# A change to a kernel

A Trainium2 kernel in raw Bass. Each change is traced through the code before it is run; then its result is given, and at the end why.

## The inputs

The reference program's inputs, by name, type and shape:

~~~text
L0_attn_x: float32 [8, 512, 128]
L0_attn_ln_gamma: float32 [128]
L0_attn_ln_beta: float32 [128]
L0_attn_W_in: float32 [128, 512]
L0_attn_conv_w: float32 [256, 1, 4]
L0_attn_conv_b: float32 [256]
L0_attn_A_log: float32 [16]
L0_attn_B_mat: float32 [16, 256]
L0_attn_C_mat: float32 [256, 16]
L0_attn_D_vec: float32 [256]
L0_attn_Wd: float32 [256, 256]
L0_attn_bd: float32 [256]
L0_attn_W_out: float32 [256, 128]
L0_ffn_router_w: float32 [128, 8]
L0_ffn_router_b: float32 [8]
L0_ffn_expert_w: float32 [8, 128, 128]
L0_ffn_expert_b: float32 [8, 128]
L1_attn_w_Q: float32 [128, 128]
L1_attn_w_K: float32 [128, 128]
L1_attn_w_V: float32 [128, 128]
L1_ffn_ew: float32 [6, 3]
L1_ffn_act_w: float32 [6]
L1_ffn_We: float32 [20, 128, 128]
L1_ffn_be: float32 [20, 128]
L1_ffn_Wq: float32 [6, 128, 128]
L1_ffn_Wk: float32 [6, 128, 128]
L1_ffn_Wv: float32 [6, 128, 128]
L1_ffn_Wo: float32 [6, 128, 128]
L1_ffn_ln_g: float32 [128]
L1_ffn_ln_b: float32 [128]
~~~

## The kernel

This version passes the check below. Parts that the changes do not touch are left out, as marked.

~~~python
from contextlib import ExitStack
import concourse.bass as bass
from concourse import mybir
F32 = mybir.dt.float32
BF16 = mybir.dt.bfloat16
ACT = mybir.ActivationFunctionType
ALU = mybir.AluOpType
AX = mybir.AxisListType
P = 128
NB = 8
L = 512
D = 128
# ... lines 13 to 18 left out
NODES = 6
# ... lines 20 to 29 left out
PKC = len(PK) * P + 3 + 4
WA = 3 * P + 2
WN = WA + 2 * P + 1
def need(e, sem, value):
    if isinstance(value, int) and value <= 0:
        return
    e.wait_ge(sem, value)
def build(nc, a):
    f = lambda name, shape: nc.dram_tensor(name, shape, F32).ap()
    w_d = f("w_d", (NODES, P, WN))
    dB_d = f("dB_d", (NB, NS, 2, L))
    hs_d = f("hs_d", (NB, NS, L))
    x2T_d, x2_d, x3_d = f("x2T_d", (NB, P, L)), f("x2_d", (NB, P, NT * D)), f("x3_d", (NB, P, NT * D))
    nodes_d = f("nodes_d", ((NODES + 1) * NB, P, L))
    with ExitStack() as ctx:
        def sb(name, shape, dt=F32):
            return ctx.enter_context(nc.sbuf_tensor(name, shape, dt))
        def sem(name):
            return ctx.enter_context(nc.semaphore(name))
        bank_x = ctx.enter_context(nc.psum_tensor("bank_x", [P, 2, 1024], F32))
        bank_s = ctx.enter_context(nc.psum_tensor("bank_s", [P, 2, 512], F32))
        bank_o = ctx.enter_context(nc.psum_tensor("bank_o", [P, 512], F32))
# ... lines 52 to 87 left out
        st_qk = [cut(WA + 2 * L) for _ in range(2)]
# ... lines 89 to 126 left out
        hn = cutw(L)
        hT = cutw(L)
# ... lines 129 to 134 left out
        db = cutw(2 * L).rearrange("p (t n) -> p t n", t=2)
        hs = cutw(L)
# ... lines 137 to 151 left out
        pk_sb = at[:, 0:NODES * PKC].rearrange("p (c n) -> p c n", c=NODES)
        po_sb = at[:, NODES * PKC:NODES * (PKC + WN)].rearrange("p (c n) -> p c n", c=NODES)
        bv_sb = at[:, NODES * (PKC + WN):NODES * (PKC + WN + 1)]
# ... lines 155 to 164 left out
        S = {}
# ... lines 166 to 168 left out
        def before(e, name, b, n=1):
# ... lines 170 to 177 left out
        names("a_", "x", "mv", "rs", "rs_link", "hn", "hT_ps", "hT_ev", "win_ps", "xs_ev", "tg", "g_ev", "yh", "th", "xs", "z_ps", "z_ev",
              "ab", "ln", "sp", "mb_ps", "mb_ev", "dB_out", "link", "link2")
        names("r_", "A", "bx", "dA", "hs", "in", "out")
        names("b_", "x", "hs", "c_ps", "y", "yo_ps", "mv", "rs", "rs_link", "x1", "xT_ps", "xT_ev", "lg_ps", "lg", "ex", "mg", "mgT_ps",
# ... lines 182 to 190 left out
        UC, U = 2 * NB, 2 * NB + NODES * NB
# ... lines 192 to 200 left out
        def at_(c, q, r):
# ... lines 202 to 204 left out
            if isinstance(q, int):
# ... lines 206 to 208 left out
            x.c, x.un = c, x.u - UC
            x.b = 2 * x.q + x.r // 2
            x.half = x.r % 2
            x.turn = x.q - QC * c.node
            return x
        def only(x, node):
            return x if x is not None and x.c.node == node else None
        def units(e, body):
            for r in range(RING):
                body(kc, 0, r)
            with e.Fori(1, QC - 1) as it:
                for r in range(RING):
                    body(kc, it, r)
            for q in (QC - 1, QC):
                for r in range(RING):
                    body(None, q, r)
            with e.Fori(QC + 1, QU - 1) as it:
                for r in range(RING):
                    body(kn, it, r)
            for r in range(RING):
                body(kn, QU - 1, r)
        def stacked(x):
            n = 16 * 2 * len(x.c.terms) * (x.turn + 1)
            return n + 16 * 2 * len(kc.terms) * QC if x.c.node else n
        def loaded(x, n_node, n_first=1):
            n = 2 * x.turn + x.r // 2 + 1
            return 16 * (n_node * n + n_first * 2 * QC) if x.c.node else 16 * n_first * n
        def led(c, q, r, k, i):
            for j in range(2):
                if i < 2:
                    yield (at_(c, q, r), 1, 12 + 2 * i + j) if k == 0 else (at_(c, q, r + 1), 0, 12 + 2 * i + j)
                else:
                    yield at_(c, q, r + 1), k, 2 * (i - 2) + j
        def paced(x, node, first):
            return node if x.c.node else first
        def led_group(c, q, r, k):
            return (at_(c, q, r), 1) if k == 0 else (at_(c, q, r + 1), 0)
        def staged(e, body, depth):
            for b in range(depth - 1):
                body(b)
            with e.Fori(depth - 1, NB) as it:
                body(it)
            for b in range(NB, NB + depth - 1):
                body(b)
        def batch(b):
            return not isinstance(b, int) or 0 <= b < NB
        @block.sync
        def _(sp):
            first_weights = ((cv[:, :, :], a["cv"]), (gb[:, :], a["gb"]), (w_in[:, :], a["w_in"]), (wd[:, :, :], a["wd"]),
                             (bmt[:, :, :], a["bmt"]), (w_out[:, :, :], a["w_out"]), (alog[:, :], a["alog"]))
            other_weights = ((cmt[:, :], a["cmt"]), (rw[:, :], a["rw"]), (rb[:, :], a["rb"]), (xw[:, :], a["xw"]), (xb[:, :], a["xb"]),
                             (wc[:, 0:2, :], a["wckq"]), (wc[:, 2, :], a["wcv"]), (lngb[:, 0, :], a["lng"]), (lngb[:, 1, :], a["lnb"]))
            assert (len(first_weights), len(other_weights)) == (N_W, N_W2)
            def weights(group, done):
                for dst, src in group:
                    sp.dma_start(dst, src).then_inc(done, 16)
            def row(t, i):
                return t[bass.ds(i, 1)].rearrange("o p n -> (o p) n")
            def when(*waits):
                for x, v in waits:
                    need(sp, x, v)
                    if not isinstance(v, int):
                        sp.sem_inc(passed, 1)
            def tokens(t, i):
                return t[bass.ds(i, 1)].rearrange("o (t p) d -> p (o t) d", p=P)
            def body(b):
                if batch(b):
                    when((S["a_hn"], b + 1))
                    sp.dma_start(xt, tokens(a["x"], b)).then_inc(S["a_x"], 16)
                if isinstance(b, int) and b == 0:
                    weights(first_weights, s_w)
                if isinstance(b, int) and b == 1:
                    weights(other_weights, s_w2)
                    sp.dma_start(pk_sb, a["pk"].rearrange("c p n -> p c n")).then_inc(S["p_in"], 16)
                b = b - 3
                if batch(b):
                    when((S["a_mb_ev"], b + 2))
                    for t, first in ((0, COL), (1, 0)):
                        sp.dma_start(dB_d[bass.ds(b, 1)][:, :, t, :].rearrange("o n l -> (o n) l"),
                                     dbx[first:first + NS, :]).then_inc(S["a_dB_out"], 16)
# ... lines 289 to 296 stand in the diff
            def body(b):
                if batch(b):
# ... lines 299 to 304 stand in the diff
                    sp.dma_start(row(x2_d, b), x2w).then_inc(S["b_out"], 16)
                    when((S["b_x2T_ev"], b + 2))
                    sp.dma_start(row(x2T_d, b), x2Tw).then_inc(S["b_outT"], 16)
            staged(sp, body, 3)
            sp.wait_ge(S["b_out"], 16 * NB + 1)
            sp.wait_ge(S["b_outT"], 16 * NB + 1)
            sp.wait_ge(S["p_out"], 16)
            sp.wait_ge(S["c_ones"], 3)
            def load_qk(x):
                if x is None:
                    return
                t, done = st_qk[x.half], S[f"c_qk{x.half}"]
                when((S["c_kh_ps"], x.u - 1), *[(S["c_qh_ps"], x.un - 1)] * x.c.node)
                if x.c.node:
                    when((S["c_store"], 16 * (x.un + 1)))
                    sp.dma_start(t[:, 0:WA], row(w_d, x.un // NB)[:, 0:WA]).then_inc(done, 16)
                    sp.dma_start(t[:, WA:WA + L], row(nodes_d, x.un)).then_inc(done, 16)
                    sp.dma_start(t[:, WA + L:WA + 2 * L], row(nodes_d, (x.un // 40) * NB + x.un % NB)).then_inc(done, 16)
                else:
                    sp.dma_start(t[:, WA:WA + L], row(x2T_d, x.u // 2)).then_inc(done, 16)
            def load_v(x):
                if x is None:
                    return
                t, done = st_v[x.half], S[f"c_v{x.half}"]
                when((S["c_v_ev"], x.u - 1))
                if x.c.node:
                    when((S["c_store"], 16 * (x.un + 1)))
                    sp.dma_start(t[:, 0:P], row(w_d, x.un // NB)[:, WA:WA + P]).then_inc(done, 16)
                    sp.dma_start(t[:, P:P + L], row(nodes_d, ((x.un // NB + 1) // 2) * NB + x.un % NB)).then_inc(done, 16)
                else:
                    sp.dma_start(t[:, P:P + L], row(x2T_d, x.u // 2)).then_inc(done, 16)
            def load_o(x):
                x = only(x, True)
                if x is None:
                    return
                when((S["c_wo_ev"], x.un - 1))
                sp.dma_start(st_o[x.half], row(w_d, x.un // NB)[:, WA + P:WN]).then_inc(S[f"c_o{x.half}"], 16)
            def stack(x):
                if x is None:
                    return
                n = x.c.np_
                done = S[f"c_stk{x.r}"]
                k_parts, q_parts = (kp_, qp) if x.c.node else (kp_[0:n], kp_[n:2 * n])
                when((S["c_ex"], 16 * (x.u - RING + 1)), (S["c_sp"], 2 * x.u + 1))
                for i, (_, part) in enumerate(x.c.terms):
                    sp.dma_start(kst[i * x.c.hd:(i + 1) * x.c.hd, x.r, :, :], k_parts[0:n, part, :]).then_inc(done, 16)
                when((S["c_sp"], 2 * x.u + 2))
                for i, (part, _) in enumerate(x.c.terms):
                    sp.dma_start(qst[i * x.c.hd:(i + 1) * x.c.hd, x.r, :, :], q_parts[0:n, part, :]).then_inc(done, 16)
            def store(x):
                x = only(x, True)
                if x is None:
                    return
                when((S["c_store"], 16 * (NB + x.un)), (S["c_wo_ev"], x.un + 1))
                sp.dma_start(row(nodes_d, x.un + NB), no_sb).then_inc(S["c_store"], 16)
            def store_x3(x):
                x = only(x, False)
                if x is None or not x.half:
                    return
                when((S["c_store"], 16 * x.b), (S["c_x3T_ev"], x.b + 1))
                sp.dma_start(row(nodes_d, x.b), no_sb).then_inc(S["c_store"], 16)
                sp.dma_start(row(x3_d, x.b), x3s).then_inc(S["c_x3out"], 16)
            def load_x2(x):
                x = only(x, False)
                if x is None or not x.half:
                    return
                when((S["c_x3"], x.b))
                sp.dma_start(x2s, row(x2_d, x.b)).then_inc(S["c_x2in"], 16)
            load_qk(at_(kc, 0, 0))
            load_qk(at_(kc, 0, 1))
            load_v(at_(kc, 0, 0))
            stack(at_(kc, 0, 0))
            load_v(at_(kc, 0, 1))
            load_qk(at_(kc, 0, 2))
            stack(at_(kc, 0, 1))
            load_qk(at_(kc, 0, 3))
            stack(at_(kc, 0, 2))
            def body(c, q, r):
                load_qk(at_(c, q, r + 4))
                load_v(at_(c, q, r + 2))
# ... lines 385 to 391 left out
            sp.wait_ge(S["c_store"], 16 * (NB + NODES * NB))
            sp.wait_ge(S["c_x3out"], 16 * NB)
            def body(b):
                if batch(b):
                    when((S["f_tT_ps"], b + 1))
                    sp.dma_start(no_sb, row(nodes_d, b + NODES * NB)).then_inc(S["f_n_in"], 16)
# ... lines 398 to 406 left out
            sp.wait_ge(S["f_out"], 16 * NB + 1)
        @block.gpsimd
        def _(pool):
# ... lines 410 to 425 left out
            def rstd(mv_, t0, t1, eps, ready, link, done):
                pool.wait_ge(*ready)
                pool.tensor_tensor(t0, mv_[:, :, 1], eps, ALU.add).then_inc(link[0], 1)
                pool.wait_ge(*link)
                pool.tensor_tensor(t1, t0, half[:, :], ALU.pow).then_inc(done, 1)
            with pool.Fori(0, NB) as b:
# ... lines 432 to 439 left out
            pool.wait_ge(S["b_x2T_ev"], NB + 1)
            pool.wait_ge(S["b_out"], 16 * NB + 1)
            pool.wait_ge(S["b_outT"], 16 * NB + 1)
# ... lines 443 to 489 left out
        def _(act):
# ... lines 491 to 494 left out
            def body(b):
# ... lines 496 to 504 left out
                if batch(b0):
                    now(act, "a_hT_ps", b0)
                    before(act, "a_win_ps", b0)
                    act.activation(hT, bank_m[:, :], ACT.Identity, bias=gb[:, 1:2], scale=gb[:, 0:1]).then_inc(S["a_hT_ev"], 1)
# ... lines 509 to 518 left out
                if batch(b2):
                    now(act, "a_mb_ps", b2)
                    before(act, "a_dB_out", b2, 32)
                    act.activation(dbx[0:NS, :], bank_o[0:NS, :], ACT.Copy)
                    act.activation(dbx[COL:COL + NS, :], bank_o[COL:COL + NS, :], ACT.Copy).then_inc(S["a_mb_ev"], 1)
            staged(act, body, 3)
            act.wait_ge(S["r_in"], 16)
            act.wait_ge(S["r_A"], 2)
            act.activation(hn, db[:, 0, :], ACT.Exp, scale=aneg[:, 1:2]).then_inc(S["r_dA"], 1)
# ... lines 528 to 533 left out
            def body(b):
                b1, b2 = b - 1, b - 2
                if batch(b1):
                    now(act, "b_xT_ps", b1)
                    before(act, "b_e_ps", b1, NT)
                    act.activation(hT, bank_m[:, :], ACT.Copy).then_inc(S["b_xT_ev"], 1)
# ... lines 540 to 563 left out
            def ev_kh(x):
# ... lines 565 to 567 left out
                if x.c.node:
                    need(act, S["c_sp"], 2 * x.u - 1)
                    act.activation(kf, bank_m[:, :], ACT.Identity, bias=st_qk[x.half][:, 3 * P + 1:WA]).then_inc(S["c_kf_ev"], 1)
# ... lines 571 to 596 left out
            def ev_pv(x, k):
# ... lines 598 to 602 left out
                act.activation(ot_sb, bank_o[:, :], ACT.Copy).then_inc(S["c_pv_ev"], 1)
# ... lines 604 to 624 left out
                               ACT.Exp, scale=x.c.scale).then_inc(S["c_ex"], 1)
            ev_kh(at_(kc, 0, 0))
            ev_v(at_(kc, 0, 0))
            ev_kh(at_(kc, 0, 1))
            ev_m(at_(kc, 0, 0), 0)
            ev_kh(at_(kc, 0, 2))
            def body(c, q, r):
                x, last, ahead = at_(c, q, r), at_(c, q, r - 1), at_(c, q, r + 3)
                for k in range(2):
                    for i in range(8):
                        exp(x, k, i)
                        if i == paced(x, 1, 3):
                            ev_pv(*((last, 1) if k == 0 else (x, 0)))
                        if i == paced(x, 5, 4):
                            ev_m(*led_group(c, q, r, k))
                        if k == 0:
                            if i == paced(x, 2, 7):
                                ev_v(at_(c, q, r + 1))
                            if i == 6:
                                ev_cT(last)
                        else:
                            if i == 2:
                                ev_qT(ahead)
                                ev_kh(only(ahead, False))
                            if i == 6:
                                ev_kh(only(ahead, True))
                            if i == 7:
                                ev_qh(ahead)
                                ev_x3T(last)
            units(act, body)
            end = at_(kn, QU - 1, RING - 1)
            ev_pv(end, 1)
            ev_cT(end)
            with act.Fori(0, NB) as b:
                now(act, "f_tT_ps", b)
                before(act, "f_nm", b)
                act.activation(ctxT, bank_m[:, :], ACT.Copy).then_inc(S["f_tT_ev"], 1)
        @block.tensor
        def _(pe):
            pe.wait_ge(s_id, 4)
            pe.wait_ge(s_w, 16 * N_W)
            xs_at = lambda b, h: xs_all[:, bass.ds((b * NH + h) * L, L)]
            def body(b):
                b0, b1, b2 = b, b - 1, b - 2
                if batch(b0):
                    now(pe, "a_hn", b0)
                    before(pe, "a_hT_ev", b0)
                    for t in range(NT):
                        mm = pe.transpose(bank_m[:, t * P:(t + 1) * P], hn[:, t * P:(t + 1) * P], ident[:, :])
                    mm.then_inc(S["a_hT_ps"], 1)
                    now(pe, "a_hT_ev", b0)
                    before(pe, "a_xs_ev", b0)
                    before(pe, "a_g_ev", b0)
                    for j in range(2 * NH):
                        mm = pe.matmul(sec(bank_x[:, j // NH, :], j % NH), w_in[:, j * P:(j + 1) * P], hT, start=True, stop=True)
                    mm.then_inc(S["a_win_ps"], 1)
                if batch(b2):
                    now(pe, "a_sp", b2)
                    before(pe, "a_mb_ev", b2)
                    for k in range(NH):
                        pe.matmul(bank_o[COL:COL + NS, :], mean_w[:, :], rl[:, k, :], start=(k == 0), stop=(k == NH - 1))
                        mm = pe.matmul(bank_o[0:NS, :], bmt[:, k, :], xs_at(b2, k), start=(k == 0), stop=(k == NH - 1))
                    mm.then_inc(S["a_mb_ps"], 1)
                if batch(b1):
                    now(pe, "a_xs", b1)
                    before(pe, "a_z_ev", b1, NH)
                    for h in range(NH):
                        for k in range(NH):
                            mm = pe.matmul(bank_s[:, h, :], wd[:, k, h * P:(h + 1) * P], xs_at(b1, k),
                                           start=(k == 0), stop=(k == NH - 1))
                    mm.then_inc(S["a_z_ps"], 1)
            staged(pe, body, 3)
            pe.wait_ge(S["p_in"], 16)
            pe.wait_ge(s_w2, 16 * N_W2)
            pe.wait_ge(S["a_g_ev"], NB + 1)
            pe.wait_ge(S["a_z_ev"], NH * NB + 1)
            for c in range(NODES):
                pe.matmul(bx0[:, c * P:(c + 1) * P], wv(c, "WeKT"), wv(c, "WkP"), start=True, stop=True)
                pe.matmul(bx1[:, c * P:(c + 1) * P], wv(c, "WeVT"), wv(c, "Wv"), start=True, stop=True)
                pe.matmul(bank_s[:, 0, c:c + 1], wv(c, "WkP"), vec(c, 1), start=True, stop=True)
                mm = pe.matmul(bank_s[:, 0, NODES + c:NODES + c + 1], wv(c, "Wv"), vec(c, 2), start=True, stop=True)
            mm.then_inc(S["p_mm"], 1)
            pe.wait_ge(S["p_ev"], 1)
            for c in range(NODES):
                mm = pe.matmul(bank_s[:, 1, c:c + 1], po_sb[:, c, WA + P:WA + 2 * P], bv_sb[:, c:c + 1], start=True, stop=True)
            mm.then_inc(S["p_mm"], 1)
            def experts(b, t):
                need(pe, S["b_sc"], NT * b + t)
                for j in range(2):
                    mm = pe.matmul(sec(bank_x[:, t % 2, :], j), hT[:, t * P:(t + 1) * P], xw[:, j * 512:(j + 1) * 512],
                                   start=True, stop=True)
                mm.then_inc(S["b_e_ps"], 1)
            def states(b, h):
                pe.matmul(bank_s[:, h, :], cmt[:, h * P:(h + 1) * P], hsb, start=True, stop=True).then_inc(S["b_c_ps"], 1)
            def body(b):
                b0, b1, b2 = b, b - 1, b - 2
                if batch(b1):
                    now(pe, "b_x1", b1)
                    need(pe, S["b_x2T_ev"], b1)
                    for t in range(NT):
                        mm = pe.transpose(bank_m[:, t * P:(t + 1) * P], hn[:, t * P:(t + 1) * P], ident[:, :])
                    mm.then_inc(S["b_xT_ps"], 1)
                if batch(b0):
                    now(pe, "b_hs", b0, 16)
                    before(pe, "b_y", b0)
                    need(pe, S["b_acc"], b0)
                    states(b0, 0)
                if batch(b1):
                    now(pe, "b_xT_ev", b1)
                    for t in range(NT):
                        mm = pe.matmul(bank_m[:, t * NE:(t + 1) * NE], hT[:, t * P:(t + 1) * P], rw[:, :], start=True, stop=True)
                    mm.then_inc(S["b_lg_ps"], 1)
                if batch(b0):
                    states(b0, 1)
                if batch(b1):
                    experts(b1, 0)
                    experts(b1, 1)
                if batch(b0):
                    now(pe, "b_y", b0)
                    before(pe, "b_mv", b0)
                    for t in range(NT):
                        for k in range(NH):
                            mm = pe.matmul(bank_o[:, t * P:(t + 1) * P], yh[:, k, t * P:(t + 1) * P], woh[:, k, :],
                                           start=(k == 0), stop=(k == NH - 1))
                    mm.then_inc(S["b_yo_ps"], 1)
                if batch(b1):
                    now(pe, "b_mg", b1)
                    for t in range(NT):
                        mm = pe.transpose(bank_m[0:NE, t * P:(t + 1) * P], lgm[:, t, :], ident[:, :])
                    mm.then_inc(S["b_mgT_ps"], 1)
                    experts(b1, 2)
                    now(pe, "b_mgT_ev", b1)
                    for t in range(NT):
                        mm = pe.matmul(bank_s[:, 0, t * P:(t + 1) * P], mgT[:, t * P:(t + 1) * P], xb[:, :], start=True, stop=True)
                    mm.then_inc(S["b_yb_ps"], 1)
                    experts(b1, 3)
                if batch(b2):
                    now(pe, "b_x2", b2)
                    before(pe, "b_x2T_ev", b2)
                    for t in range(NT):
                        mm = pe.transpose(bank_m[:, t * P:(t + 1) * P], x2w[:, t * P:(t + 1) * P], ident[:, :])
                    mm.then_inc(S["b_x2T_ps"], 1)
            staged(pe, body, 3)
            reader = [None]
            def misc(sem_, value):
                if reader[0] is not None:
                    need(pe, *reader[0])
                reader[0] = (sem_, value)
            def proj_q(x):
                x = only(x, True)
                if x is None:
                    return
                t = st_qk[x.half]
                need(pe, S[f"c_qk{x.half}"], loaded(x, kn.loads_qk))
                misc(S["c_q_ev"], x.un + 1)
                pe.matmul(bank_m[:, :], t[:, 0:P], t[:, WA:WA + L], start=True, stop=True).then_inc(S["c_qT_ps"], 1)
            def proj_kh(x):
                if x is None:
                    return
                t = st_qk[x.half]
                need(pe, S[f"c_qk{x.half}"], loaded(x, kn.loads_qk))
                misc(S["c_kf_ev"], x.u + 1)
                w, src = (t[:, 2 * P:3 * P], t[:, WA + L:WA + 2 * L]) if x.c.node else (wc[:, x.half, :], t[:, WA:WA + L])
                pe.matmul(bank_m[:, :], w, src, start=True, stop=True).then_inc(S["c_kh_ps"], 1)
            def proj_qh(x):
                x = only(x, True)
                if x is None:
                    return
# ... lines 793 to 805 left out
            def scores(x, k, n):
# ... lines 807 to 813 left out
                pe.matmul(bank_s[:, n % 2, :], qst[0:x.c.R, x.r, h, t * P:(t + 1) * P], kst[0:x.c.R, x.r, h, :],
# ... lines 815 to 833 left out
            def output(x, k, kp, step, steps):
# ... lines 835 to 843 left out
                for h in range(GH):
                    mm = pe.matmul(bank_o[COL * h:COL * (h + 1), cols], vaug[x.half][:, 2 * kp + j, GH * k + h, :],
# ... lines 846 to 885 left out
            pe.wait_ge(S["b_x2T_ev"], NB + 1)
# ... lines 887 to 897 left out
            def body(c, q, r):
                x, last, ahead = at_(c, q, r), at_(c, q, r - 1), at_(c, q, r + 3)
                in_loop = not isinstance(q, int)
# ... lines 901 to 940 left out
            with pe.Fori(0, NB) as b:
# ... lines 942 to 944 left out
                    mm = pe.transpose(bank_m[:, t * P:(t + 1) * P], no_sb[:, t * P:(t + 1) * P], ident[:, :])
                mm.then_inc(S["f_tT_ps"], 1)
        @block.vector
        def _(dve):
            dve.wait_ge(s_w, 16 * N_W)
            dve.wait_ge(s_c, 5 + NE)
            dve.tensor_scalar(cvh[:, :, :], cv[:, :, 0:KC + 1], 0.5, None, ALU.mult).then_inc(s_c, 1)
            dve.tensor_scalar(woh[:, :, :], w_out[:, :, :], 0.5, None, ALU.mult).then_inc(s_c, 1)
            def stats(src, st_, mv_, link, base, done):
                for t in range(NT):
                    dve.bn_stats(st_[:, t, :], src[:, t * D:(t + 1) * D]).then_inc(link, 1)
                need(dve, link, base + NT)
                dve.sem_inc(passed, 1)
                for t in range(NT):
                    i = dve.bn_aggr(mv_[:, t, :], st_[:, t, :])
                i.then_inc(done, 1)
            def normalise(dst, src, mv_, rs_, done):
                for t in range(NT):
                    i = dve.tensor_scalar(dst[:, t * D:(t + 1) * D], src[:, t * D:(t + 1) * D], mv_[:, t, 0:1], rs_[:, t:t + 1],
                                          ALU.subtract, ALU.mult)
                i.then_inc(done, 1)
            class Links:
                def __init__(self, name, per, b):
                    self.sem, self.per, self.b, self.n = S[name], per, b, 0
                def count(self, ins):
                    self.n += 1
                    assert self.n <= self.per
                    return ins.then_inc(self.sem, 1)
                def base(self):
                    return self.per * self.b + 1 + self.n
                def wait(self, back=0):
                    dve.wait_ge(self.sem, self.base() - back)
            xtf = xt.rearrange("p t d -> p (t d)")
            halves = lambda t, b: t[:, bass.ds(b * NH * L, NH * L)]
            flat = lambda t: t.rearrange("p h n -> p (h n)")
            dve.wait_ge(s_c, 5 + NE + 2)
            def body(b):
                b0, b1, b2 = b, b - 1, b - 2
                if batch(b0):
                    now(dve, "a_x", b0, 16)
                    before(dve, "a_hn", b0)
                    stats(xtf, sta, mva, S["a_link"], NT * b0 + 1, S["a_mv"])
                if batch(b1):
                    now(dve, "a_xs_ev", b1)
                    before(dve, "a_xs", b1)
                    v = Links("a_link2", NH * KC - 1, b1)
                    taps(v, range(0, 2))
                if batch(b0):
                    now(dve, "a_rs", b0)
                    before(dve, "a_hT_ps", b0)
                    normalise(hn, xtf, mva, rsa, S["a_hn"])
                if batch(b1):
                    taps(v, range(2, KC))
                if batch(b2):
                    now(dve, "a_ln", b2)
                    dve.scalar_tensor_tensor(rl, rl, 0.0, ab, ALU.max, ALU.add).then_inc(S["a_sp"], 1)
                if batch(b1):
                    now(dve, "a_th", b1)
                    now(dve, "a_yh", b1)
                    dve.scalar_tensor_tensor(halves(xs_all, b1), flat(tg), 1.0, flat(yh), ALU.add, ALU.mult).then_inc(S["a_xs"], 1)
                if batch(b0):
                    now(dve, "a_tg", b0)
                    dve.scalar_tensor_tensor(halves(sg_all, b0), flat(tg), 1.0, bx1, ALU.add, ALU.mult).then_inc(S["a_g_ev"], 1)
                if batch(b1):
                    now(dve, "a_z_ps", b1)
                    before(dve, "a_mb_ps", b1)
                    for h in range(NH):
                        dve.tensor_scalar(rl[:, h, :], bank_s[:, h, :], cv[:, h, KC + 2:KC + 3], None, ALU.add).then_inc(S["a_z_ev"], 1)
            def taps(v, js):
                for j in js:
                    for h in range(NH):
                        if j == 0:
                            i = dve.tensor_scalar(yh[:, h, :], cbuf[:, h, KC:KC + L], cvh[:, h, KC - 1:KC], cvh[:, h, KC:KC + 1],
                                                  ALU.mult, ALU.add)
                        else:
                            v.wait(1)
                            i = dve.scalar_tensor_tensor(yh[:, h, :], cbuf[:, h, KC - j:KC - j + L],
                                                         cvh[:, h, KC - 1 - j:KC - j], yh[:, h, :], ALU.mult, ALU.add)
                        if (j, h) == (KC - 1, NH - 1):
                            i.then_inc(S["a_yh"], 1)
# ... lines 1025 to 1030 stand in the diff
                po = po_sb[:, c, :]
                dve.tensor_scalar(po[:, 0:P], wv(c, "WeQ"), vec(c, 3), None, ALU.mult)
                dve.tensor_copy(po[:, P:2 * P], wv(c, "WqP"))
                dve.tensor_scalar(po[:, 2 * P:3 * P], bx0[:, c * P:(c + 1) * P], vec(c, 4), None, ALU.mult)
                dve.tensor_scalar(po[:, 3 * P:3 * P + 1], vec(c, 0), vec(c, 3), None, ALU.mult)
                dve.tensor_scalar(po[:, 3 * P + 1:WA], bank_s[:, 0, c:c + 1], vec(c, 4), None, ALU.mult)
                dve.tensor_scalar(po[:, WA:WA + P], bx1[:, c * P:(c + 1) * P], vec(c, 5), None, ALU.mult)
# ... lines 1038 to 1050 stand in the diff
                if batch(b1):
                    now(dve, "b_lg_ps", b1)
                    B.count(dve.tensor_tensor(lg, bank_m[:, 0:NT * NE].rearrange("p (t e) -> p t e", t=NT),
                                              rb[:, :].unsqueeze(1).broadcast_to([P, NT, NE]), ALU.add))
                    B.wait()
                    B.count(dve.tensor_reduce(mx, lg, AX.X, ALU.max))
                    B.wait()
                    dve.tensor_scalar(nmx, mx, -1.0, None, ALU.mult).then_inc(S["b_lg"], 1)
                    before(dve, "b_mgT_ps", b1)
                    before(dve, "b_sc", b1, NT)
                    B.count(dve.tensor_tensor(lgm, lg, mx.unsqueeze(2).broadcast_to([P, NT, NE]), ALU.is_equal))
                if batch(b0):
                    for h in range(NH):
                        now(dve, "b_c_ps", b0, 2, h + 1)
                        A.count(dve.scalar_tensor_tensor(yh[:, h, :], xs_all[:, bass.ds((b0 * NH + h) * L, L)], cv[:, h, KC + 1:KC + 2],
                                                         bank_s[:, h, :], ALU.mult, ALU.add))
                if batch(b1):
                    B.wait()
                    B.count(dve.tensor_tensor(lgm, lgm, rank[:, :].unsqueeze(1).broadcast_to([P, NT, NE]), ALU.mult))
                if batch(b0):
                    A.wait()
                    dve.tensor_tensor(flat(yh), flat(yh), halves(sg_all, b0), ALU.mult).then_inc(S["b_y"], 1)
                if batch(b1):
                    B.wait()
                    B.count(dve.tensor_reduce(fm, lgm, AX.X, ALU.max))
                    B.wait()
                    B.count(dve.tensor_tensor(lgm, lgm, fm.unsqueeze(2).broadcast_to([P, NT, NE]), ALU.is_equal))
                    now(dve, "b_ex", b1, NT)
                    B.count(dve.reciprocal(mx, sm))
                    B.wait()
                    dve.tensor_tensor(lgm, lgm, mx.unsqueeze(2).broadcast_to([P, NT, NE]), ALU.mult).then_inc(S["b_mg"], 1)
                if batch(b2):
                    now(dve, "b_rs2", b2)
                    before(dve, "b_x2T_ps", b2)
                    before(dve, "b_out", b2, 16)
                    normalise(x2w, tg[:, 1, :], mvb, rsb, S["b_x2"])
                if batch(b0):
                    now(dve, "b_x", b0, 16)
                    now(dve, "b_yo_ps", b0)
                    before(dve, "b_x1", b0)
                    A.count(dve.scalar_tensor_tensor(tg[:, 0, :], xtf, 2.0, bank_o[:, :], ALU.mult, ALU.add))
                    A.wait()
                    stats(tg[:, 0, :], sta, mva, A.sem, A.base(), S["b_mv"])
                if batch(b1):
                    for t in range(2):
                        expert_sum(b1, t)
                    now(dve, "b_yb_ps", b1)
                    before(dve, "b_x2", b1)
                    dve.tensor_tensor(tg[:, 1, :], bank_s[:, 0, :], hn, ALU.add).then_inc(S["b_acc"], 1)
                if batch(b0):
                    now(dve, "b_rs", b0)
                    before(dve, "b_xT_ps", b0)
                    before(dve, "b_acc", b0)
                    normalise(hn, tg[:, 0, :], mva, rsa, S["b_x1"])
                if batch(b1):
                    for t in range(2, NT):
                        expert_sum(b1, t)
                    now(dve, "b_red", b1, NT)
                    now(dve, "b_acc", b1)
                    B.count(dve.tensor_tensor(tg[:, 1, :], tg[:, 1, :], esum, ALU.add))
                    B.wait()
                    stats(tg[:, 1, :], sta, mvb, B.sem, B.base(), S["b_mv2"])
            def expert_sum(b, t):
                now(dve, "b_sc", b, NT, t + 1)
                dve.tensor_reduce(esum[:, t * D:(t + 1) * D], scaled[t % 2].rearrange("p e d -> p d e"), AX.X, ALU.add).then_inc(S["b_red"], 1)
            staged(dve, body, 3)
            def reduce(x, k, n):
                if x is None:
                    return
                need(dve, S["c_s_ps"], 16 * (2 * x.u + k) + n + 1)
                dve.tensor_reduce(nm[:, k, n:n + 1], bank_s[:, n % 2, :], AX.X, ALU.max, negate=True).then_inc(S["c_red"], 1)
            def parts(x, k, step):
                if x is None:
                    return
                G = 2 * x.u + k
                if step == 0:
                    need(dve, S["c_red"], 16 * G + 16)
                    need(dve, S["c_mT_ps"], G)
                    dve.tensor_copy(mp[:, 0:16], nm[:, k, :]).then_inc(S["c_link"], 1)
                else:
# ... lines 1131 to 1138 left out
            def divide(x, k, step):
# ... lines 1140 to 1152 left out
                dve.tensor_tensor(dst.rearrange("p t (h m) -> p t h m", h=GH), o4[:, :, :, 0:x.c.hd],
                                  rec.unsqueeze(3).broadcast_to([P, NT, GH, x.c.hd]), ALU.mult).then_inc(S["c_ot_ev"], 1)
            def node_out(x):
# ... lines 1156 to 1159 left out
                need(dve, S["c_store"], 16 * (NB + x.un))
                dve.scalar_tensor_tensor(no_sb, bank_m[:, :], st_o[x.half][:, P:P + 1], q_sb[x.r], ALU.add, ALU.add).then_inc(S["c_wo_ev"], 1)
            def residual(x, step):
# ... lines 1163 to 1165 left out
                if step == 0:
                    need(dve, S["c_x2in"], 16 * x.b + 16)
                    need(dve, S["c_ot_ev"], 4 * x.b + 4)
                    dve.tensor_tensor(ctx_sb, ctx_sb, x2s, ALU.add).then_inc(S["c_xlink"], 1)
# ... lines 1170 to 1208 left out
            def body(b):
# ... lines 1210 to 1214 left out
                if batch(b1):
# ... lines 1216 to 1220 left out
                    v.count(dve.tensor_tensor(c3, c3, g0, ALU.mult))
                    v.wait()
                    v.count(dve.tensor_tensor(c3, c3, b0_, ALU.add))
                    v.wait()
                    now(dve, "f_x3_in", b1, 16)
                    dve.tensor_tensor(ctx_sb, ctx_sb, x2s, ALU.add).then_inc(S["f_z"], 1)
# ... lines 1227 to 1232 left out
def kernel(**inputs):
# ... lines 1234 to 1249 left out
    for c in range(NODES):
# ... lines 1251 to 1257 left out
    arrays = {
        "x": i["L0_attn_x"], "cv": cv, "gb": np.stack([i["L0_attn_ln_gamma"], i["L0_attn_ln_beta"]], 1),
        "alog": np.tile(i["L0_attn_A_log"], NB)[:, None], "w_in": i["L0_attn_W_in"], "wd": blocks(i["L0_attn_Wd"]),
# ... lines 1261 to 1269 left out
    a["out"] = nc.dram_tensor("out_x", (NB, L, D), F32, kind="ExternalOutput").ap()
# ... lines 1271 to 1273 left out
~~~

## The check

Each version is built for the chip and then run in the instruction-level simulator with its race detector on. The run must end, and the outputs must be finite and agree with the reference within bounds. A version can fail by a data race, a semaphore race, a deadlock, NaN or inf, wrong values, a read of memory that it has not written, or a refusal by the build. The simulator fills memory that was never written with NaN and refuses most reads of bytes that still belong to an earlier tile.

## Change 1, to the kernel above

~~~diff
--- before.py
+++ after.py
@@ -289,8 +289,6 @@
             staged(sp, body, 4)
             sp.wait_ge(S["a_dB_out"], 32 * NB + 1)
             sp.dma_start(db, dB_d.rearrange("b n t l -> (b n) t l")).then_inc(S["r_in"], 16)
-            sp.wait_ge(S["p_ev"], 2)
-            sp.dma_start(w_d.rearrange("c p n -> p c n"), po_sb).then_inc(S["p_out"], 16)
             sp.wait_ge(S["r_hs"], 1)
             sp.dma_start(hs_d.rearrange("b n l -> (b n) l"), hs).then_inc(S["r_out"], 16)
             sp.wait_ge(S["r_out"], 16)
@@ -299,6 +297,9 @@
                     when((S["b_mv"], b + 1), (S["b_c_ps"], 2 * b + 1))
                     sp.dma_start(xt, tokens(a["x"], b)).then_inc(S["b_x"], 16)
                     sp.dma_start(hsb, row(hs_d, b)).then_inc(S["b_hs"], 16)
+                if isinstance(b, int) and b == 0:
+                    sp.wait_ge(S["p_ev"], 2)
+                    sp.dma_start(w_d.rearrange("c p n -> p c n"), po_sb).then_inc(S["p_out"], 16)
                 b = b - 2
                 if batch(b):
                     when((S["b_x2"], b + 2))
@@ -1025,6 +1026,11 @@
                         else:
                             v.count(i)
             staged(dve, body, 3)
+            dve.wait_ge(S["r_in"], 16)
+            dve.tensor_tensor(hT, db[:, 1, :], db[:, 0, :], ALU.mult).then_inc(S["r_bx"], 1)
+            dve.wait_ge(S["r_dA"], 1)
+            dve.wait_ge(S["r_bx"], 1)
+            dve.tensor_tensor_scan(hs, hn, hT, 0.0, ALU.mult, ALU.add).then_inc(S["r_hs"], 1)
             dve.wait_ge(S["p_mm"], 1)
             dve.wait_ge(s_w2, 16 * N_W2)
             for c in range(NODES):
@@ -1038,13 +1044,8 @@
                 dve.tensor_scalar(bv_sb[:, c:c + 1], bank_s[:, 0, NODES + c:NODES + c + 1], vec(c, 5), None, ALU.mult)
                 i = dve.tensor_scalar(po[:, WA + P:WA + 2 * P], wv(c, "Wo"), vec(c, 6), None, ALU.mult)
             i.then_inc(S["p_ev"], 1)
-            dve.wait_ge(S["r_in"], 16)
-            dve.tensor_tensor(hT, db[:, 1, :], db[:, 0, :], ALU.mult).then_inc(S["r_bx"], 1)
             dve.wait_ge(S["p_mm"], 2)
             dve.tensor_copy(po_sb[:, :, WN - 1], bank_s[:, 1, 0:NODES]).then_inc(S["p_ev"], 1)
-            dve.wait_ge(S["r_dA"], 1)
-            dve.wait_ge(S["r_bx"], 1)
-            dve.tensor_tensor_scan(hs, hn, hT, 0.0, ALU.mult, ALU.add).then_inc(S["r_hs"], 1)
             def body(b):
                 b0, b1, b2 = b, b - 1, b - 2
                 A, B = Links("b_link", 2 + 1 + NT, b0), Links("b_link2", 7 + 1 + NT, b1)
~~~

### Trace

1. Hunks in order.
 - SP, after the a phase: removes the wait on `p_ev` 2 and the `w_d` store from `po_sb`.
 - SP, b-phase `body`: at int `b == 0`, after the loads into `xt` and `hsb`, inserts that wait and store (`p_out`).
 - DVE, after `staged`: the `r_in` wait, the `hT` product (`r_bx`), the `r_dA` wait and the scan into `hs` (`r_hs`) now precede the `p_mm` 1 wait.
 - DVE, after the node products: the same lines removed. What remains is wait `p_mm` 2, then the copy from `bank_s[:, 1, 0:NODES]` into `po_sb`, `p_ev`.

2. SP store placement. `staged(sp, body, 3)` runs `body(0)` and `body(1)` as ints, a Fori from 2 to 8, then `body(8)` and `body(9)`. The test stands before `b = b - 2`, so the store issues once, at the first body. `p_out` still reaches 16 before `sp.wait_ge(S["p_out"], 16)`, which precedes any `row(w_d, ...)` load. That count closes.

3. Does the new order deadlock? DVE needs `r_in`: SP issues it after `a_dB_out` reaches 32·8+1, which follows ACT's copies and PE's last a-phase matmuls. None of these needs the DVE node products. `r_dA` needs `r_in` and `r_A` 2; the producer of `r_A` is left out. PE reaches `p_mm` 1 from `p_in`, `s_w2`, `a_g_ev` and `a_z_ev`, all supplied earlier. Then DVE gives `p_ev` 1, PE gives `p_mm` 2, DVE gives `p_ev` 2, and SP proceeds. SP issues `b_hs` before it waits for `p_ev` 2, and DVE waits for no SP event in between. The printed lines contain no cycle.

4. May `hT` be overwritten earlier, now that the `p_mm` 1 wait comes later? The last reader is PE's `w_in` matmul at b0 = 7. PE's `a_mb_ps` for b2 = 7 is issued two trips later, and the Trainium skill, on the tensor engine, says MATMULs complete in program order. That increment leads through `a_mb_ev`, `a_dB_out` and `r_in` to DVE. Closed by `dve.wait_ge(S["r_in"], 16)`. The scan's operands are guarded: `hn` by `r_dA`, `hT` by the kept wait on `r_bx`.

5. `bank_s[:, 0, :]` and `bank_x`: can PE's b phase overwrite them under the node products? DVE's reads of `bx0`, `bx1` and `bank_s[:, 0, ...]` all come before the `p_ev` 1 increment on the last product. PE executes `pe.wait_ge(S["p_ev"], 1)` before its second group and before the b phase. Those reads are protected.

6. `bank_s[:, 1, :]`: what keeps PE off it until the copy `dve.tensor_copy(po_sb[:, :, WN - 1], bank_s[:, 1, 0:NODES])` ends? That read begins after `p_mm` 2 and signals only `p_ev` 2. PE never waits for `p_ev` 2. After the `p_mm` 2 increment PE enters `body(0)`: b1 = -1 and b2 = -2 are skipped; b0 = 0 runs `now(pe, "b_hs", b0, 16)`, `before(pe, "b_y", b0)` and `need(pe, S["b_acc"], 0)`, which returns at once. `states(0, 0)` then writes `bank_s[:, 0, :]`, and `states(0, 1)` writes all 512 columns of `bank_s[:, 1, :]` with no further wait.

7. Does `b_hs` carry the order? Before the change it did twice: SP waited for `p_ev` 2 ahead of the `hsb` load, and `r_hs` came from a scan after the copy. Now the chain is scan, `r_hs`, `hs_d` store, `r_out` 16, `hsb` load, `b_hs`. The scan stands before the copy on DVE, so `r_hs` says nothing about the copy, and SP's `sp.wait_ge(S["p_ev"], 2)` follows the `hsb` load. Both edges are gone.

8. Could `b_y` or SP's own gates carry it? The helper `before` is left out. Its first-trip wait can only be met by a starting increment: the first real `b_y` needs `b_c_ps` from both `states` calls, so a real one would deadlock. Likewise SP's `b_mv` 1 and `b_c_ps` 1 at b = 0 precede any real work of the b phase. None of them follows the copy on a printed line.

9. Consequence: DVE's read and PE's write of partitions 0 to 127, columns 0 to 5 of `bank_s` half 1 are unordered. The Trainium skill's PSUM page says that the hardware does not arbitrate between engines on one bank and quadrant, so the pair must be guarded by a semaphore. In time the copy is short and may well finish first, since PE must first run `states(0, 0)`. The missing edge remains.

10. Weighing: step 6 is the only fault found. Values may come out right on a typical schedule, but a race detector looks for the missing order. The forecast is a data race on `bank_s[:, 1, 0:NODES]` between the DVE copy and `states(0, 1)`.

Verdict before the run: it fails with a data race (chance of passing: 8 in 100).

### Result

The version failed with a data race.

~~~text
PsumBankConflict: PSUM bank conflict (core 0): DVE READ(bank_s) and the earlier PE WRITE(bank_s) both use PSUM bank 5, partitions 0-31, and nothing orders them: the earlier instruction is PE instruction #160 and engine DVE is only synchronized with PE instructions through #158.
Prior Instruction I-4848 :  PE Matmult out=[dt.float32@bank_s_set+512:[[1024, 128], [1, 512]]] in=[dt.float32@big_set+25096:[[30720, 16], [1, 512]], dt.float32@cmt_set+128:[[256, 16], [1, 128]]] start_tensor_calc=True stop_tensor_calc=True tile_size=(32, 128) tile_position=(0, 0)  update:S[b_c_ps]++1
Current Instruction I-11349 : DVE TensorCopy wait:S[p_mm]>=2 out=[dt.float32@at_set+6060:[[15360, 128], [643, 6]]] in=[dt.float32@bank_s_set+512:[[1024, 128], [1, 6]]]  update:S[p_ev]++1
Prior Instruction Traceback:
  File
~~~

## Trying a fix

Step 6 found it: PE #160, I-4848, is `states(0, 1)`, writing bank 5 with `b_c_ps`; DVE's I-11349 is the copy after `p_mm` 2, synchronized only through PE #158. PE needs `p_ev` 2 before the b phase; waiting there keeps the early scan and late store.

~~~diff
--- before.py
+++ after.py
@@ -710,4 +710,5 @@
                 mm = pe.matmul(bank_s[:, 1, c:c + 1], po_sb[:, c, WA + P:WA + 2 * P], bv_sb[:, c:c + 1], start=True, stop=True)
             mm.then_inc(S["p_mm"], 1)
+            pe.wait_ge(S["p_ev"], 2)
             def experts(b, t):
                 need(pe, S["b_sc"], NT * b + t)
~~~

The copy's completion raises `p_ev` to 2, so every b-phase write of `bank_s` by PE now follows the read. PE has already issued the matmuls that give `p_mm` 2, and DVE waits for nothing later from PE before that copy, so no cycle forms. No count or space changes. The remaining risk is a buffer alias in left-out lines, exposed by loading `xt` and `hsb` before the node products end; none is visible. Chance of passing: 90 in 100.

The patched version passed the check.

The pass confirms that one wait on `p_ev` 2 orders the copy before `states(0, 1)` without a deadlock, and that the alias feared in left-out lines did not show. It proves nothing of a chip, where the patched version was not run. The patch cures the fault. It gives up the overlap of the copy with `states(0, 0)`, which writes the other half; a wait just before `states(0, 1)` would keep it.

## Why change 1 failed

The deciding rule, from the message and the Trainium skill's PSUM page, is that two engines on one bank and quadrant need an order. In the passing kernel the scan stood after the copy, so `r_hs`, `r_out` and `b_hs` carried the copy's end to PE; SP's wait on `p_ev` 2 before the `hsb` load did so too.

A chip could be harmed: the page reports collisions as errors with wrong data, and a `states` write that lands before the copy would replace the six columns that the copy reads (not run).

The trace in hindsight. The forecast was right. Step 6 decided it, and step 7 showed both lost edges; both hold. Step 9's "may well finish first" was a guess about timing, and the message goes against it by calling the PE write the earlier access. Step 8 rested on the left-out `before`, and step 3 on the unseen producer of `r_A`. The failure settles the doubt in step 8: no unseen wait ordered the write and the copy. The patched version ran clean with the `hT` order of step 4, but no run tested that order alone.

To carry over. When an instruction that signals, or a semaphore wait, is moved earlier or later, list every access whose order ran through it, in SBUF and DRAM as well as in PSUM. Then check that each one is still ordered with the next conflicting access by some other chain.
